# A change to a kernel

A Trainium2 kernel in raw Bass. Each change is traced through the code before it is run; then its result is given, and at the end why.

## The inputs

From the reference program:

~~~python
kernel_name = 'mk_hybrid_d1_jaxref_r8_54b01c'
~~~

The reference program's inputs, by name, type and shape:

~~~text
L0_attn_a_x: float32 [16, 256, 128]
L0_attn_a_Wq: float32 [128, 128]
L0_attn_a_bq: float32 [128]
L0_attn_a_Wk: float32 [128, 128]
L0_attn_a_bk: float32 [128]
L0_attn_a_Wv: float32 [128, 128]
L0_attn_a_bv: float32 [128]
L0_attn_a_Wo: float32 [128, 128]
L0_attn_a_bo: float32 [128]
L0_attn_b_w_attn: float32 [128, 384]
L0_attn_b_b_attn: float32 [384]
L0_attn_b_w_proj: float32 [128, 128]
L0_attn_b_b_proj: float32 [128]
L0_ffn_w_gate: int32 [384, 128]
L0_ffn_w_up: int32 [384, 128]
L0_ffn_w_down: int32 [128, 384]
~~~

## The kernel

This version passes the check below. Parts that the changes do not touch are left out, as marked.

~~~python
from contextlib import ExitStack
import concourse.bass as bass
from concourse import mybir
import numpy as np
F32 = mybir.dt.float32
BF16 = mybir.dt.bfloat16
F32R = mybir.dt.float32r
I32 = mybir.dt.int32
ALU = mybir.AluOpType
ACT = mybir.ActivationFunctionType
AX = mybir.AxisListType
B, T, D, H = 16, 256, 128, 16
HD = D // H
P = 128
# ... lines 15 to 18 left out
SCALE = float(np.float32(1.0) / np.sqrt(np.float32(HD)))
STACKS = 4
PARTS = 3
STACK = PARTS * PARTS * HD
# ... lines 23 to 28 left out
BISECTIONS = 28
W_SCALE = float(np.float32(1.0 / 127.0))
Q = 4
SEM = 16
ITEMS = 2 * B
# ... lines 34 to 39 stand in the diff
WB_COLS = 898
CC = dict(ident=0, cos=128, sin=384, invk=640, seg=896)
CC_COLS = 1152
CO = dict(mask=0, maskT=128, key_rows=256, query_rows=512)
CO_COLS = 768
ONCE = dict(set_v=-14, ones=-31, bulk=-22, sum_bias=20, fold_bias=22, cast_masks=24, cast_weights=40)
# ... lines 46 to 62 left out
def allocate(nc, ctx):
# ... lines 64 to 66 left out
    m.x = sb("x", [P, B * TT, D])
    m.x2 = sb("x2", [P, B * TT, D])
    m.wa = sb("wa", [P, WA_COLS])
# ... lines 70 to 74 left out
    m.cc = sb("cc", [P, CC_COLS])
# ... lines 76 to 82 left out
    m.bias = sb("out_bias", [P, 2, D])
# ... lines 84 to 107 left out
    m.ts = sb("rope_sin_terms", [P, 2, T])
    m.qk = sb("qk", [P, 2, T])
# ... lines 110 to 122 left out
    m.xb = sb("x_plus_bias", [P, TT, D])
    m.z8 = sb("top8", [P, 2, H, TT, 8])
    m.cs = sb("top8_sums", [P, H, TT, 8])
    m.excess = sb("excess", [P, B, H, TT])
# ... lines 127 to 134 left out
    m.z_rows, m.z_work = m.tc, m.ts
    m.banks = ctx.enter_context(nc.psum_tensor("banks", [P, 8, 512], F32))
    m.passed = {e.engine: ctx.enter_context(nc.semaphore(f"passed_{n}"))
                for n, e in (("sp", nc.sync), ("pool", nc.gpsimd), ("dve", nc.vector), ("act", nc.scalar), ("pe", nc.tensor))}
# ... lines 139 to 141 left out
def v_soft(v, tt, first):
    halves = v[:, tt, 0:528].rearrange("p (g x) -> p g x", g=2)[:, :, 0:256]
    return halves.rearrange("p g (e c) -> p g e c", c=32)[:, :, :, first:first + HD]
def v_plain(v, tt):
    groups = v[:, tt, 0:V_ROW].rearrange("p (g x) -> p g x", g=Q)[:, :, 0:128]
    return groups.rearrange("p g (i c) -> p g i c", c=32)[:, :, :, 0:HD]
def is_soft(n):
    return n < B
def wait(eng, s, value):
    if value > 0:
        eng.wait_ge(s, value)
# ... lines 153 to 176 stand in the diff
    if n == ITEMS - 1 and what in EARLIER_LAST:
        nearer = 19 if what == "fxT" else 21
    if n == ITEMS - 2 and what in LATER_LAST_BUT_ONE:
        nearer = 14 if what == "hid0" else 5
    at = AT[what] if is_soft(n) else PLAIN.get(what, AT[what])
    return 16 * n + at - nearer
TURNS = {what: {turn(n, what): n for n in range(ITEMS)} for what in AT}
def due(step, what):
    return TURNS[what].get(step)
def spare_products(step):
    if step in SPARE:
        return SPARE[step]
    return SPARE_SCORES if 0 <= step < SPARE_END and not any(dense_uses(step)) else 0
DENSE_USES = ("q", "k", "v", "fxT", "shift", "gu0", "gu1", "gu2", "xT", "down", "proj")
DENSE_BANKS = (5, 6, 7)
# ... lines 192 to 204 stand in the diff
        eng.sem_inc(m.passed[eng.engine], 1)
    elif value > 0:
        eng.wait_ge(s, value)
class Programs:
    pass
def general_programs(nc, ctx, m, io):
    def sem(name):
        return ctx.enter_context(nc.semaphore(f"g_{name}"))
# ... lines 213 to 221 left out
    q_split = sem("q_split")
    k_split = sem("k_split")
# ... lines 224 to 275 left out
    def sp_program(sp):
        def batch(b):
            wait_apart(m, sp, q_split, b + 1)
            wait_apart(m, sp, k_split, b + 1)
# ... lines 280 to 286 left out
            for rep in range(PARTS):
                rows = slice(rep * PARTS * HD, (rep + 1) * PARTS * HD)
                sp.dma_start(qs[rows, :, :], q_rows[rep * HD:(rep + PARTS) * HD]).then_inc(stack_loaded, SEM)
                sp.dma_start(ks[rows, :, :], k_rows[0:PARTS * HD]).then_inc(stack_loaded, SEM)
            wait_apart(m, sp, dense_free, used(b, "shift") + 1)
# ... lines 292 to 295 left out
        sp.wait_ge(stored, B * SEM)
    def pool_program(pool):
        def split(b, which):
            step, done, store, each = ((q_step, q_split, q_stored, 2 * SEM), (k_step, k_split, k_stored, SEM))[which]
            qk = m.qk[:, which, :]
            wait_apart(m, pool, dense_free, used(b, "q") + 1)
            wait_apart(m, pool, store, b * each)
            pool.tensor_copy(m.parts[:, 0, which, :], qk).then_inc(step, 1)
            wait_apart(m, pool, step, b * 3 + 1)
            pool.tensor_tensor(qk, qk, m.parts[:, 0, which, :], ALU.subtract).then_inc(step, 1)
            wait_apart(m, pool, step, b * 3 + 2)
            pool.tensor_copy(m.parts[:, 1, which, :], qk).then_inc(step, 1)
            wait_apart(m, pool, step, b * 3 + 3)
            pool.tensor_tensor(m.parts[:, 2, which, :], qk, m.parts[:, 1, which, :], ALU.subtract).then_inc(done, 1)
        def batch(b):
            wait_apart(m, pool, var_ready, b * TT + TT)
            pool.tensor_scalar(m.a_ve[:, :], m.a_mv[:, :, 1], EPS, None, ALU.add).then_inc(eps_added, 1)
# ... lines 313 to 332 left out
            pool.tensor_scalar(m.f_ve[:, :], m.f_mv[:, :, 1], EPS, None, ALU.add).then_inc(f_eps, 1)
# ... lines 334 to 336 left out
    def dve_program(dve):
        def bisect_head(b, h):
            wait_apart(m, dve, scores_ready, b * H + (h + 1))
            bank = score_banks[:, h % 2, :]
# ... lines 341 to 383 left out
            dve.tensor_scalar(m.nm[:, 0, h, :], m.z_sum[:, :], -1.0, None, ALU.mult).then_inc(reduced, 1)
        def batch(b):
# ... lines 386 to 391 left out
            for tt in range(TT):
                dve.tensor_scalar(m.a_xhat[:, tt, :], tile(m.x, b, tt), m.a_mv[:, tt, 0:1], m.a_rstd[:, tt:tt + 1],
                                  ALU.subtract, ALU.mult).then_inc(xhat_ready, 1)
            wait_apart(m, dve, dense_full, used(b, "q") + 1)
            dve.tensor_scalar(m.qk[:, 0, :], dense[:, 0:T], w[:, at["bq"]:at["bq"] + 1], SCALE, ALU.add, ALU.mult)
            dve.tensor_scalar(m.qk[:, 1, :], dense[:, T:2 * T], w[:, at["bk"]:at["bk"] + 1], None,
                              ALU.add).then_inc(dense_free, 1)
            wait_apart(m, dve, dense_full, used(b, "v") + 1)
            bv = w[:, at["bv"]:at["bv"] + D].rearrange("p (g i d) -> p g i d", g=Q, d=HD)
            for tt in range(TT):
                ins = dve.tensor_tensor(v_plain(v, tt),
# ... lines 403 to 409 left out
            dve.tensor_tensor(m.x2[:, bass.ds(b * TT, TT), :], dense[:, 0:TT * D].rearrange("p (q d) -> p q d", q=TT),
                              m.xb[:, :, :], ALU.add).then_inc(dense_free, 1)
# ... lines 412 to 418 left out
            for tt in range(TT):
                dve.tensor_scalar(m.f_xhat[:, tt, :], tile(m.x2, b, tt), m.f_mv[:, tt, 0:1], m.f_rstd[:, tt:tt + 1],
                                  ALU.subtract, ALU.mult).then_inc(f_xhat, 1)
            for c in range(NC_H):
                wait_apart(m, dve, f_gate_read, b * NC_H + (c + 1))
                dve.scalar_tensor_tensor(m.t1[:, 0, :], m.th[:, 0, :], 1.0, gate_up_bank[:, T:2 * T], ALU.add,
                                         ALU.mult).then_inc(f_times, 1)
                wait_apart(m, dve, f_times, b * NC_H + (c + 1))
                dve.tensor_tensor(m.hid[:, c, :], m.t1[:, 0, :], m.g05[:, 0, :], ALU.mult).then_inc(f_hidden, 1)
            wait_apart(m, dve, f_down, b + 1)
            dve.tensor_tensor(m.x2[:, bass.ds(b * TT, TT), :], turn_bank[:, 0:TT * D].rearrange("p (q d) -> p q d", q=TT),
                              m.x2[:, bass.ds(b * TT, TT), :], ALU.add).then_inc(f_done, 1)
        batches(dve, batch)
    def act_program(act):
        def batch(b):
            wait_apart(m, act, dense_full, used(b, "xT") + 1)
            act.copy(m.a_xT[:, :], dense[:, 0:T]).then_inc(dense_free, 1)
            wait_apart(m, act, dense_full, used(b, "shift") + 1)
# ... lines 437 to 447 left out
            for c in range(NC_H):
                wait_apart(m, act, f_gate_up, b * NC_H + (c + 1))
                act.activation(m.th[:, 0, :], gate_up_bank[:, 0:T], ACT.Tanh, scale=0.5)
                act.activation(m.g05[:, 0, :], gate_up_bank[:, 0:T], ACT.Copy, scale=0.5).then_inc(f_gate_read, 1)
        batches(act, batch)
    def pe_program(pe):
        def batch(b):
# ... lines 455 to 481 left out
            wait_apart(m, pe, dense_free, used(b, "shift"))
# ... lines 483 to 532 left out
    programs.sp = sp_program
# ... lines 534 to 538 left out
def main_phase(nc, ctx, m, io):
    def sem(name):
        return ctx.enter_context(nc.semaphore(name))
# ... lines 542 to 581 left out
    q_split = sem("q_split")
    k_split = sem("k_split")
# ... lines 584 to 600 left out
    pv_done = sem("pv_done")
    ot_ready = sem("ot_ready")
    ot_stored = sem("ot_stored")
    oc_loaded = sem("oc_loaded")
    den_loaded = sem("den_loaded")
# ... lines 606 to 611 stand in the diff
    hid_ready = sem("hid_ready")
    out_stored = sem("out_stored")
    flag_step = sem("flag_step")
    counted = sem("counted")
    main_done = sem("main_done")
    q_image = nc.dram_tensor("q_image", [5, P, T], BF16, kind="Internal").ap()
    k_image = nc.dram_tensor("k_image", [PARTS, P, T], BF16, kind="Internal").ap()
    o_image = nc.dram_tensor("o_image", [2, Q, 4, HD, T], F32, kind="Internal").ap()
# ... lines 620 to 624 left out
    ident = m.cc[:, CC["ident"]:CC["ident"] + P]
# ... lines 626 to 634 left out
    last_rows = (m.tc[:, 0, :], m.tc[:, 1, :], m.ts[:, 0, :])
    place = number_dense_uses()
    def bank(use, n):
        return m.banks[:, DENSE_BANKS[place[use, n][1]], :]
    def wait_filled(eng, use, n):
        turn, i = place[use, n]
        eng.wait_ge(full[i], turn + 1)
    def wait_freed(eng, use, n):
        turn, i = place[use, n]
        eng.wait_ge(freed[i], turn + 1)
# ... lines 645 to 649 left out
    def frees(ins, use, n):
        ins.then_inc(freed[place[use, n][1]], 1)
    def q_loads(n):
        return 3 * n + max(n - B, 0)
    def weights(n):
        return (m.wa, WA) if is_soft(n) else (m.wb, WB)
    def tiles(x, n):
        b = n % B
        return x[:, b * TT:(b + 1) * TT, :]
    def home(n):
        return m.x if is_soft(n) else m.x2
    general = general_programs(nc, ctx, m, io)
    with nc.Block() as block:
        @block.sync
        def _(sp):
            def store_q(n):
                sp.wait_ge(q_split, n + 1)
# ... lines 667 to 669 left out
                sp.dma_start(q_image[0:3].rearrange("s p t -> p s t"), m.parts[:, :, 0, :]).then_inc(q_stored, SEM)
                sp.dma_start(q_image[3:5].rearrange("s p t -> p s t"), m.parts[:, 0:2, 0, :]).then_inc(q_stored, SEM)
            def store_k(n):
                sp.wait_ge(k_split, n + 1)
                wait(sp, k_loaded, n * (3 * SEM))
# ... lines 675 to 680 stand in the diff
                wait(sp, shifted_ready, (n - STACKS + 1) * H)
                first, last, loaded = (0, H // 2, first_q_loaded) if n == 0 else (0, H, q_loaded)
                for rep in range(PARTS):
                    rows = slice(rep * PARTS * HD, (rep + 1) * PARTS * HD)
                    sp.dma_start(m.qs[r][rows, first:last, :], q_rows[rep * HD:(rep + PARTS) * HD, first:last])\
                      .then_inc(loaded, SEM)
                if not is_soft(n):
                    sp.dma_start(m.qs[r][STACK:SHIFTED, :, :], m.zero_rows[:, :]).then_inc(q_loaded, SEM)
            def load_k(n):
# ... lines 690 to 693 left out
                for rep in range(PARTS):
                    rows = slice(rep * PARTS * HD, (rep + 1) * PARTS * HD)
                    sp.dma_start(m.ks[r][rows, first:last, :], k_rows[0:PARTS * HD, first:last]).then_inc(loaded, SEM)
            def load_other_heads():
                for rep in range(PARTS):
                    rows = slice(rep * PARTS * HD, (rep + 1) * PARTS * HD)
                    sp.dma_start(m.qs[0][rows, H // 2:H, :], q_rows[rep * HD:(rep + PARTS) * HD, H // 2:H])\
                      .then_inc(q_loaded, SEM)
                for rep in range(PARTS):
                    rows = slice(rep * PARTS * HD, (rep + 1) * PARTS * HD)
                    sp.dma_start(m.ks[0][rows, H // 2:H, :], k_rows[0:PARTS * HD, H // 2:H]).then_inc(k_loaded, SEM)
            def load_shift(n):
                wait_freed(sp, "shift", n)
# ... lines 707 to 728 left out
            def load_rden(n):
                sp.wait_ge(rden_stored, (n + 1) * SEM)
                wait(sp, ocn_ready, n)
                src = r_image.rearrange("h (o t) -> h o t", o=1).broadcast_to((H, HD, T))
                sp.dma_start(m.rden[:, :], src).then_inc(rden_loaded, SEM)
            def store_x(n):
                wait_freed(sp, "down", n)
                sp.dma_start(tiles(out_d, n), tiles(m.x2, n)).then_inc(out_stored, SEM)
            sp.dma_start(m.x[:, 0:TT, :], x_d[:, 0:TT, :]).then_inc(x_loaded, SEM)
            sp.dma_start(m.cc[:, 0:CC["cos"]], io["consts"][:, 0:CC["cos"]]).then_inc(ident_loaded, SEM)
            sp.dma_start(m.wa[:, 0:WA["v"]], io["wa"][:, 0:WA["v"]]).then_inc(wqk_loaded, SEM)
            sp.dma_start(m.cc[:, CC["cos"]:CC["invk"]], io["consts"][:, CC["cos"]:CC["invk"]]).then_inc(rope_loaded, SEM)
            sp.dma_start(m.wa[:, WA["v"]:], io["wa"][:, WA["v"]:]).then_inc(wvo_loaded, SEM)
            sp.dma_start(m.x[:, TT:NEAR * TT, :], x_d[:, TT:NEAR * TT, :]).then_inc(x_near_loaded, SEM)
            for step in range(FIRST_STEP, LAST_STEP):
                if step == ONCE["ones"]:
# ... lines 745 to 750 stand in the diff
                    store_out(n)
                if (n := due(step, "store_q")) is not None:
                    store_q(n)
                if (n := due(step, "store_k")) is not None:
                    store_k(n)
                if (n := due(step, "load_q")) is not None:
                    load_q(n)
                if (n := due(step, "load_out")) is not None and is_soft(n):
                    load_out(n)
                if (n := due(step, "load_k")) is not None:
                    load_k(n)
                    if n == 0:
                        load_other_heads()
                if (n := due(step, "store_rden")) is not None and is_soft(n):
                    store_rden(n)
                if (n := due(step, "load_rden")) is not None and is_soft(n):
                    load_rden(n)
                if (n := due(step, "store_x")) is not None and not is_soft(n):
                    store_x(n)
            sp.wait_ge(flag_step, 3)
            redo = sp.value_load(m.redo[0:1, 0:1], min_val=0, max_val=1)
            sp.wait_ge(out_stored, B * SEM)
# ... lines 773 to 776 left out
        def _(pool):
            def rstd_a(n):
                pool.wait_ge(a_var, n * TT + TT)
                pool.tensor_scalar(m.a_neg[:, :], m.a_mv[:, :, 0], -1.0, None, ALU.mult).then_inc(a_rstd, 1)
# ... lines 781 to 784 left out
                pool.tensor_tensor(m.a_bias[:, :], m.a_neg[:, :], m.a_rstd[:, :], ALU.mult).then_inc(a_bias, 1)
            def rstd_f(n):
                pool.wait_ge(f_var, n * TT + TT)
                pool.tensor_scalar(m.f_neg[:, :], m.f_mv[:, :, 0], -1.0, None, ALU.mult).then_inc(f_rstd, 1)
# ... lines 789 to 791 left out
                pool.wait_ge(f_rstd, 2 * n + 2)
                pool.tensor_tensor(m.f_bias[:, :], m.f_neg[:, :], m.f_rstd[:, :], ALU.mult).then_inc(f_bias, 1)
            def split(n, which):
                step, done, stored, each = ((q_step, q_split, q_stored, 2 * SEM), (k_step, k_split, k_stored, SEM))[which]
# ... lines 796 to 802 stand in the diff
                    pool.wait_ge(step, base)
                wait(pool, stored, n * each)
                pool.tensor_copy(high, qk).then_inc(step, 1)
                pool.wait_ge(step, base + 1)
                pool.tensor_tensor(qk, qk, high, ALU.subtract).then_inc(step, 1)
                pool.wait_ge(step, base + 2)
                pool.tensor_copy(middle, qk).then_inc(step, 1)
                pool.wait_ge(step, base + 3)
                pool.tensor_tensor(low, qk, middle, ALU.subtract).then_inc(done, 1)
            def split_shift(n):
                if is_soft(n):
                    pool.wait_ge(reduced, (n + 1) * H)
                else:
                    pool.wait_ge(tau_step, (n - B) * 3 + 3)
                if n > 0:
                    wait_filled(pool, "shift", n - 1)
# ... lines 819 to 827 left out
            def note_excess(n):
                pool.wait_ge(tau_step, (n - B) * 3 + 3)
                pool.tensor_tensor(m.excess[:, n - B, :, :], m.z8[:, n % 2, :, :, 7], m.nm[:, n % STACKS, :, :], ALU.add)\
                    .then_inc(excess_ready, 1)
            def add_bias(n):
# ... lines 833 to 836 left out
                kind = 0 if is_soft(n) else 1
                for tt in range(TT):
                    pool.tensor_tensor(m.xb[:, tt, :], tiles(m.x, n)[:, tt, :], m.bias[:, kind, :], ALU.add)\
                        .then_inc(xb_ready, 1)
            def normalise(n):
# ... lines 842 to 845 left out
                pool.tensor_tensor(m.ocn[:, :], m.oc[:, :], m.rden[:, :], ALU.mult).then_inc(ocn_ready, 1)
            def hidden(n, c):
                wait_freed(pool, f"gu{c}", n)
                if n > 0:
                    wait_filled(pool, "down", n - 1)
                k = (n * NC_H + c) % 3
                pool.tensor_tensor(m.hid[:, c, :], m.t1[:, k, :], m.g05[:, k, :], ALU.mult).then_inc(hid_ready, 1)
# ... lines 853 to 868 left out
            for step in range(FIRST_STEP, LAST_STEP):
# ... lines 870 to 893 left out
                if (n := due(step, "v")) is not None and B <= n < B + STACKS:
# ... lines 895 to 901 left out
        def _(dve):
            def stats_a(n):
# ... lines 904 to 907 left out
                elif is_soft(n):
                    dve.wait_ge(x_rest_loaded[x_piece(n)], SEM)
                else:
                    wait_freed(dve, "down", n - B)
                for tt in range(TT):
                    dve.bn_stats(m.a_stats[:, tt, :], tiles(m.x, n)[:, tt, :]).then_inc(a_stats, 1)
            def aggregate_a(n):
# ... lines 915 to 919 left out
                dve.tensor_scalar(m.a_ve[:, :], m.a_mv[:, :, 1], EPS, None, ALU.add).then_inc(a_eps, 1)
# ... lines 921 to 924 left out
            def aggregate_f(n):
# ... lines 926 to 930 left out
                dve.tensor_scalar(m.f_ve[:, :], m.f_mv[:, :, 1], EPS, None, ALU.add).then_inc(f_eps, 1)
            def rope_cos(n, which, use):
                wait(dve, (q_split, k_split)[which], n)
                if n == 0:
                    dve.wait_ge(rope_loaded, SEM)
                    dve.wait_ge(wqk_loaded, SEM)
                wait_filled(dve, use, n)
# ... lines 938 to 943 stand in the diff
                frees(dve.scalar_tensor_tensor(m.ts[:, which, :], bank(use, n)[:, T:2 * T], m.wa[:, bias:bias + 1],
                                               m.cc[:, CC["sin"]:CC["sin"] + T], ALU.add, ALU.mult), use, n)
            def split_first_k():
                qk = m.qk[:, 1, :]
                high, middle, low = (m.parts[:, s, 1, :] for s in range(PARTS))
                wait_freed(dve, "k", 0)
                dve.tensor_tensor(qk, m.tc[:, 1, :], m.ts[:, 1, :], ALU.add).then_inc(k_step, 1)
                dve.wait_ge(k_step, 1)
                dve.tensor_copy(high, qk).then_inc(k_step, 1)
                dve.wait_ge(k_step, 2)
                dve.tensor_tensor(qk, qk, high, ALU.subtract).then_inc(k_step, 1)
                dve.wait_ge(k_step, 3)
                dve.tensor_copy(middle, qk).then_inc(k_step, 1)
                dve.wait_ge(k_step, 4)
                dve.tensor_tensor(low, qk, middle, ALU.subtract).then_inc(k_split, 1)
            def reduce_head(n, h):
                dve.wait_ge(scores_ready, n * H + (h + 1))
                scores = score_banks[:, h % 2, :]
                if is_soft(n):
                    dve.tensor_reduce(m.nm[:, n % STACKS, h, :], scores.rearrange("p (q k) -> p q k", q=TT), AX.X,
                                      ALU.max, negate=True).then_inc(reduced, 1)
                else:
                    if h == 0:
                        wait(dve, excess_ready, n - B - 1)
# ... lines 968 to 975 left out
            def last_hidden(n, c):
                wait_freed(dve, f"gu{c}", n)
                k = (n * NC_H + c) % 3
                dve.scalar_tensor_tensor(last_rows[c], bank(f"gu{c}", n)[:, 0:T], 0.5 * W_SCALE * W_SCALE, m.t1[:, k, :],
                                         ALU.mult, ALU.mult).then_inc(last_hid_ready, 1)
            def tau(n):
                b = n - B
# ... lines 983 to 986 left out
                dve.tensor_tensor_scan(cs, m.cc[:, CC["seg"]:CC["seg"] + 256], z, 0.0, ALU.mult,
                                       ALU.add).then_inc(tau_step, 1)
                dve.wait_ge(tau_step, b * 3 + 1)
                dve.scalar_tensor_tensor(cs, cs, -1.0, m.cc[:, CC["invk"]:CC["invk"] + 256], ALU.add,
                                         ALU.mult).then_inc(tau_step, 1)
# ... lines 992 to 1009 left out
            def up_times(n, c):
# ... lines 1011 to 1014 left out
                frees(dve.scalar_tensor_tensor(m.t1[:, turn % 3, :], m.th[:, turn % 3, :], 1.0, bank(use, n)[:, T:2 * T],
                                               ALU.add, ALU.mult), use, n)
            def residual_f(n):
                wait_filled(dve, "down", n)
                x = tiles(home(n), n)
                frees(dve.tensor_tensor(x, bank("down", n)[:, 0:TT * D].rearrange("p (q d) -> p q d", q=TT), x, ALU.add),
                      "down", n)
            def cast_masks():
# ... lines 1023 to 1026 left out
                dve.tensor_scalar(m.bq_scaled[:, :], m.wb[:, WB["bq"]:WB["bq"] + 1], SCALE, None,
                                  ALU.mult).then_inc(bq_ready, 1)
            def cast_weights():
                for which, name in enumerate(("key_rows", "query_rows")):
                    dve.tensor_copy(m.mask_rows[:, which, :], m.co[0:MASK_ROWS, CO[name]:CO[name] + T])\
# ... lines 1032 to 1034 left out
                dve.tensor_scalar(m.wf[:, :], m.wf_int[:, :], W_SCALE, None, ALU.mult).then_inc(dequantised, 1)
            def fold_bias():
                dve.wait_ge(bias_summed, 1)
                dve.tensor_tensor(m.bias[:, 0, :], out_bank[:, 0:D], m.wa[:, WA["bo"]:WA["bo"] + D],
                                  ALU.add).then_inc(bias_ready, 1)
                dve.tensor_tensor(m.bias[:, 1, :], out_bank[:, D:2 * D], m.wb[:, WB["bo"]:WB["bo"] + D],
                                  ALU.add).then_inc(bias_ready, 1)
            for step in range(FIRST_STEP, LAST_STEP):
# ... lines 1043 to 1054 left out
                if (n := due(step, "residual")) is not None:
                    residual(n)
                if (n := due(step, "f_bn")) is not None:
                    stats_f(n)
                if (n := due(step, "f_aggr")) is not None:
# ... lines 1060 to 1072 stand in the diff
                if (n := due(step, "invert")) is not None and is_soft(n):
                    invert(n)
                if (n := due(step, "a_bn")) is not None:
                    stats_a(n)
                if (n := due(step, "a_aggr")) is not None:
# ... lines 1078 to 1085 left out
                if (n := due(step, "f_residual")) is not None:
# ... lines 1087 to 1090 left out
                if step == FLAG["found"]:
                    dve.wait_ge(excess_ready, B)
# ... lines 1093 to 1104 left out
        def _(act):
            def take_xT(n):
# ... lines 1107 to 1109 left out
                frees(act.copy(m.a_xT[:, :], bank("xT", n)[:, 0:T]), "xT", n)
            def take_qk(n):
                wait(act, q_split, n)
                wait(act, k_split, n)
                if n == B:
                    act.wait_ge(bq_ready, 1)
                wait_filled(act, "q", n)
# ... lines 1117 to 1122 stand in the diff
                    wait_filled(act, "xT", n - 1)
                for tt in range(TT):
                    act.activation(m.a_xhat[:, tt, :], tiles(m.x, n)[:, tt, :], ACT.Identity, bias=m.a_bias[:, tt:tt + 1],
                                   scale=m.a_rstd[:, tt:tt + 1]).then_inc(a_xhat, 1)
            def norm_f(n):
# ... lines 1128 to 1130 left out
                for tt in range(TT):
                    act.activation(m.f_xhat[:, tt, :], tiles(home(n), n)[:, tt, :], ACT.Identity, bias=m.f_bias[:, tt:tt + 1],
                                   scale=m.f_rstd[:, tt:tt + 1]).then_inc(f_xhat, 1)
            def take_v(n):
# ... lines 1135 to 1137 left out
                if B <= n < B + STACKS:
                    act.wait_ge(v_cleared, n - B + 1)
                wait_filled(act, "v", n)
                v = m.v[n % STACKS]
                for tt in range(TT):
                    src = bank("v", n)[:, tt * D:(tt + 1) * D]
                    if is_soft(n):
                        ins = act.copy(v_soft(v, tt, 0), src.rearrange("p (g e d) -> p g e d", g=2, d=HD))
                    else:
                        ins = act.copy(v_plain(v, tt), src.rearrange("p (g i d) -> p g i d", g=Q, d=HD))
                frees(ins, "v", n)
            def take_shift(n):
                wait(act, shift_rows, n * SEM)
                wait_filled(act, "shift", n)
                rows = bank("shift", n)[0:PARTS * H, :].bitcast(BF16)
                frees(act.copy(m.nmT[:, :], rows[:, 0:T]), "shift", n)
            def probs(n, j):
# ... lines 1155 to 1157 left out
                size = 2 * T if is_soft(n) else T + P
                act.activation(m.pt[:, (n * Q + g) % GROUPS, i, 0:size], shifted_bank(n, j)[:, 0:size],
                               ACT.Exp if is_soft(n) else ACT.Relu,
                               scale=SCALE if is_soft(n) else 1.0).then_inc(probs_ready, 1)
            def take_out(n):
                act.wait_ge(pv_done, n * Q + Q)
                if is_soft(n):
                    wait(act, ot_stored, n * (2 * SEM))
                    act.copy(m.ot[:, :, :], out_bank.rearrange("p (g t) -> p g t", g=2)).then_inc(ot_ready, 1)
                else:
                    if n >= B + 2:
                        wait_filled(act, "proj", n - 2)
                    act.copy(m.ob[:, n % 2, :], out_bank[:, 0:T]).then_inc(ot_ready, 1)
            def take_fxT(n):
# ... lines 1172 to 1174 left out
                act.copy(m.f_high[:, :], bank("fxT", n)[:, 0:T]).then_inc(f_high, 1)
            def gate(n, c):
# ... lines 1177 to 1179 left out
                src = bank(f"gu{c}", n)[:, 0:T]
                ins = act.activation(m.th[:, turn % 3, :], src, ACT.Tanh, scale=0.5 * W_SCALE)
                if n < ITEMS - 1:
                    ins = act.activation(m.g05[:, turn % 3, :], src, ACT.Copy, scale=0.5 * W_SCALE * W_SCALE)
                ins.then_inc(gate_read, 1)
            def load_mask_rows(r, which):
                stack = (m.ks, m.qs)[which][r]
                act.wait_ge(mask_rows_cast, 2)
                for first, end in MASK_PIECES:
                    rows = m.mask_rows[first:end, which, :].rearrange("c (o t) -> c o t", o=1)
                    act.dma_start(stack[SHIFTED + first:SHIFTED + end, :, :], rows.broadcast_to((end - first, H, T)))\
                      .then_inc(mask_rows_loaded, SEM)
            def load_weights():
                act.dma_start(m.wb[:, :], io["wb"]).then_inc(wb_loaded, SEM)
                act.dma_start(m.cc[:, CC["invk"]:], io["consts"][:, CC["invk"]:CC_COLS]).then_inc(masks_loaded, SEM)
                act.dma_start(m.co[:, :], io["consts"][:, CC_COLS:]).then_inc(masks_loaded, SEM)
                act.dma_start(m.wf_int[:, :], io["wf"]).then_inc(wf_loaded, SEM)
            for step in range(FIRST_STEP, LAST_STEP):
# ... lines 1198 to 1203 left out
                n, j = divmod(step - 5 * H, H)
                if 0 <= n < 2 * STACKS and j == 13:
                    load_mask_rows(*divmod(n, 2))
                if (n := due(step, "take_out")) is not None:
# ... lines 1208 to 1213 stand in the diff
                    take_fxT(n)
                if (n := due(step, "shift")) is not None:
                    take_shift(n)
                if (n := due(step, "xT")) is not None:
# ... lines 1218 to 1221 left out
                if (n := due(step, "a_norm")) is not None:
# ... lines 1223 to 1234 left out
        def _(pe):
            def transpose_x(n):
# ... lines 1237 to 1240 left out
                for tt in range(TT):
                    ins = pe.transpose(bank("xT", n)[:, tt * P:(tt + 1) * P], m.a_xhat[:, tt, :], ident)
                fills(ins, "xT", n)
            def project(n, use):
                w, at = weights(n)
                if n == 0:
                    pe.wait_ge(wqk_loaded, SEM)
                if n == B:
                    pe.wait_ge(wb_loaded, SEM)
# ... lines 1250 to 1256 stand in the diff
                fills(ins, use, n)
            def project_v(n):
                w, at = weights(n)
                if n == 0:
                    pe.wait_ge(wvo_loaded, SEM)
                wait_for_turn(pe, "v", n)
                for tt in range(TT):
                    ins = pe.matmul(bank("v", n)[:, tt * D:(tt + 1) * D], m.a_xT[:, tt * P:(tt + 1) * P],
                                    w[:, at["v"]:at["v"] + D], start=True, stop=True)
                fills(ins, "v", n)
            def transpose_shift(n):
                pe.wait_ge(shift_split, n + 1)
                wait_for_turn(pe, "shift", n)
                rows = bank("shift", n).bitcast(BF16)
# ... lines 1271 to 1273 left out
                fills(ins, "shift", n)
            def project_out(n):
                w, at = weights(n)
                if is_soft(n):
# ... lines 1278 to 1280 left out
                src = m.ocn if is_soft(n) else m.ob[:, n % 2, :]
                wait_for_turn(pe, "proj", n)
                for tt in range(TT):
                    ins = pe.matmul(bank("proj", n)[:, tt * D:(tt + 1) * D], src[:, tt * P:(tt + 1) * P],
                                    w[:, at["o"]:at["o"] + D], start=True, stop=True)
                fills(ins, "proj", n)
            def transpose_fx(n):
                pe.wait_ge(f_xhat, n * TT + TT)
                wait_for_turn(pe, "fxT", n)
                for tt in range(TT):
                    ins = pe.transpose(bank("fxT", n)[:, tt * P:(tt + 1) * P], m.f_xhat[:, tt, :], ident)
                fills(ins, "fxT", n)
            def gate_and_up(n, c):
# ... lines 1294 to 1299 left out
                for at, w in ((0, gate_w), (T, up_w)):
                    out = bank(use, n)[:, at:at + T]
# ... lines 1302 to 1304 left out
            def down(n):
# ... lines 1306 to 1308 left out
                wait_for_turn(pe, "down", n)
# ... lines 1310 to 1314 left out
            def last_down(n):
                wait_for_turn(pe, "down", n)
# ... lines 1317 to 1417 left out
            for step in range(FIRST_STEP, LAST_STEP):
# ... lines 1419 to 1425 left out
                for use, n in dense_uses(step):
# ... lines 1427 to 1438 left out
                    elif use == "down" and n < ITEMS - 1:
                        down(n)
                    elif use == "down":
# ... lines 1442 to 1450 left out
                if 0 <= n < B and g % Q == 0:
# ... lines 1452 to 1455 left out
                if B <= n < ITEMS and g % (2 * Q) == 0:
# ... lines 1457 to 1472 left out
def causal_rows():
    f32 = np.float32
    keys, queries = np.zeros((MASK_ROWS, P), f32), np.zeros((MASK_ROWS, P), f32)
    for row in range(MASK_ROWS):
        first = REST + 2 * row
        keys[row, first], keys[row, first + 1] = f32(2.0 ** -43), f32(2.0 ** 43)
# ... lines 1479 to 1484 stand in the diff
    once = c[:, CC_COLS:]
    c[:, CC["ident"]:CC["ident"] + P] = np.eye(P, dtype=f32)
    inv = f32(1.0) / f32(10000.0) ** (np.arange(0, HD, 2, dtype=f32) / f32(HD))
    freqs = np.arange(T, dtype=f32)[:, None] * inv[None, :]
# ... lines 1489 to 1496 stand in the diff
    c[:, CC["invk"]:CC["invk"] + 256] = np.tile(f32(1.0) / np.arange(1, 9, dtype=f32), 32)
    key_rows, query_rows = causal_rows()
    once[0:MASK_ROWS, CO["key_rows"]:CO["key_rows"] + T] = np.tile(key_rows, TT)
    once[0:MASK_ROWS, CO["query_rows"]:CO["query_rows"] + T] = np.tile(query_rows, TT)
    c[:, CC["seg"]:CC["seg"] + 256] = np.tile(np.arange(8) > 0, 32)
    return c
def kernel(**inputs):
    import concourse.bacc as _bacc
# ... lines 1505 to 1511 stand in the diff
        return np.broadcast_to(v, (P, D))
# ... lines 1513 to 1521 stand in the diff
        wat[:, 0:D][:, dm], wat[:, D:2 * D][:, dm], wat[:, 2 * D:], a["L0_attn_b_w_proj"][plain_rows],
        bat[0:D][dm, None], bat[D:2 * D][dm, None], spread(bat[2 * D:]), columns(bat[2 * D:][plain_rows]),
        spread(a["L0_attn_b_b_proj"])], axis=1)
    wf = np.concatenate([
        a["L0_ffn_w_gate"].T, a["L0_ffn_w_up"].T,
        a["L0_ffn_w_down"].T.reshape(NC_H, P, D).transpose(1, 0, 2).reshape(P, HIDDEN)], axis=1)
    arrays = {"x": a["L0_attn_a_x"], "wa": wa, "wb": wb, "wf": wf, "consts": shape_constants()}
    arrays = {n: np.ascontiguousarray(v) for n, v in arrays.items()}
# ... lines 1530 to 1532 left out
    io["out"] = nc.dram_tensor("out_0", (B, T, D), F32, kind="ExternalOutput").ap()
# ... lines 1534 to 1536 left out
~~~

## The check

Each version is built for the chip and then run in the instruction-level simulator with its race detector on. The run must end, and the outputs must be finite and agree with the reference within bounds. A version can fail by a data race, a semaphore race, a deadlock, NaN or inf, wrong values, a read of memory that it has not written, or a refusal by the build. The simulator fills memory that was never written with NaN and refuses most reads of bytes that still belong to an earlier tile. The race detector takes semaphore waits and drains, with what follows from them, as order. Queue order serves between TensorE's matmuls and transposes, except in the row-tile case below; on another engine it does not order a compute instruction's write after an earlier compute instruction's read, whatever the distance. It also counts as data races, when nothing orders them, two engines on one PSUM bank and 32-partition quadrant, reads included; two matmuls from different row tiles of one tiling mode into one bank and quadrant; and two Pool instructions in which different Q7 cores both read or both write the same 16 partitions, the cores being counted from each operand's start partition. A wait on an engine's compute instruction covers its earlier compute instructions. Most reads of SBUF or PSUM bytes last written under another tensor's name are refused, padding included.

## Change 1, to the kernel above

~~~diff
--- before.py
+++ after.py
@@ -34,6 +34,7 @@
 V_ROW = 544
 NEAR = 3
 GROUPS = 3
+TURNED_BY_PE = 2
 WA = dict(q=0, qs=128, k=256, ks=384, bq=512, bqs=513, bk=514, bks=515, v=516, o=644, bvc=772, bo=900)
 WA_COLS = 1028
 WB = dict(q=0, k=128, v=256, o=384, bq=512, bk=513, bv=514, bvc=642, bo=770)
@@ -153,24 +154,28 @@
 FIRST_STEP = -32
 LAST_STEP = 16 * (ITEMS - 1) + 96
 AT = dict(a_bn=-29, a_aggr=-28, a_rstd=-27, a_norm=-24, xT=-23, q=-21, k=-18, v=-17,
-          cos_q=-21, sin_q=-21, cos_k=-18, sin_k=-18, take_v=-13,
-          split_q=-18, split_k=-16, store_q=-15, store_k=-12, load_q=-12, load_k=-8,
+          cos_q=-20, sin_q=-21, cos_k=-20, sin_k=-18, take_v=-13, swap=-20,
+          split_q=-17, split_k=-15, store_q=-14, store_k=-10, load_q=-11, load_k=-7,
           tau=16, shift_split_soft=17, shift_split_plain=18, excess=20, shift=23, load_shift=24,
           pass2=30, pv=36, pv_pairs=40, take_out=49, store_out=50, load_out=53, invert=57, store_rden=57, load_rden=60,
           xb=66, normalise=65, proj=71, residual=72, f_bn=72, f_aggr=73, f_rstd=75, f_norm=76,
           fxT=78, gu0=82, gu1=84, gu2=86, up0=83, up1=84, up2=87, hid0=85, hid1=87, hid2=89,
-          down=91, f_residual=92, store_x=92)
-PLAIN = dict(a_bn=-30, a_norm=-25, v=-16, take_v=-14, store_k=-13, load_q=-13, shift_split_plain=20, shift=22,
-             load_shift=23, load_rden=61, xb=67, f_aggr=72, up1=85, hid1=89, down=92)
+          down=93, f_residual=94, store_x=92)
+PLAIN = dict(a_bn=-30, a_norm=-25, v=-16, take_v=-14, split_q=-18, split_k=-16, store_q=-15, store_k=-13, load_q=-13,
+             load_k=-8, shift_split_plain=20, shift=22,
+             load_shift=23, load_rden=61, xb=67, f_aggr=72, up1=85, hid1=89, down=92, f_residual=92)
 LATE = ("xb", "proj", "residual", "f_bn", "f_aggr", "f_rstd", "f_norm", "fxT", "gu0", "gu1", "gu2", "up0", "up1", "up2",
         "hid0", "hid1", "hid2", "down", "f_residual", "store_x")
 EARLIER_LAST = ("xb", "proj", "residual", "f_bn", "f_aggr", "f_rstd", "f_norm", "fxT")
 LATER_LAST_BUT_ONE = ("hid0", "down", "f_residual", "store_x")
 FLAG = {"found": 16 * (ITEMS - 1) + 49, "counted": 16 * (ITEMS - 1) + 54, "noted": 16 * (ITEMS - 1) + 58}
+FIRST = dict(cos_q=-21, cos_k=-18, split_q=-18, split_k=-16, store_q=-15, store_k=-12, load_q=-12, load_k=-8)
 SECOND = dict(a_bn=-17, a_aggr=-17, a_rstd=-17, a_norm=-16, xT=-15, q=-14, cos_q=-14, sin_q=-14,
               k=-13, cos_k=-13, sin_k=-13, v=-10, take_v=-9, split_q=-13, split_k=-12, store_q=-7, load_q=-5,
               store_k=-5, load_k=-2)
 def turn(n, what):
+    if n == 0 and what in FIRST:
+        return FIRST[what]
     if n == 1 and what in SECOND:
         return SECOND[what]
     nearer = min(16, 8 * (n - B + 1)) if n >= B and what in LATE else 0
@@ -192,13 +197,15 @@
 def dense_uses(step):
     for use in DENSE_USES:
         n = due(step, use)
-        if n is not None and (use != "k" or is_soft(n)):
+        if n is not None and (use != "k" or n < TURNED_BY_PE):
             yield use, n
 def number_dense_uses():
     order = [u for step in range(FIRST_STEP, LAST_STEP) for u in dense_uses(step)]
     return {u: divmod(i, len(DENSE_BANKS)) for i, u in enumerate(order)}
 def q_steps(n):
-    return 4 * min(n, B) + 3 * max(n - B, 0)
+    return 4 * min(n, TURNED_BY_PE) + 5 * max(min(n, B) - TURNED_BY_PE, 0) + 3 * max(n - B, 0)
+def is_swapped(n):
+    return TURNED_BY_PE <= n < B
 def wait_apart(m, eng, s, value):
     if not isinstance(value, int):
         eng.wait_ge(s, value)
@@ -606,6 +613,8 @@
     rden_ready = sem("rden_ready")
     rden_stored = sem("rden_stored")
     rden_loaded = sem("rden_loaded")
+    raw_ready = sem("raw_ready")
+    swapped = sem("swapped")
     ocn_ready = sem("ocn_ready")
     xb_ready = sem("xb_ready")
     gate_read = sem("gate_read")
@@ -675,6 +684,13 @@
                 if n == 1:
                     sp.wait_ge(first_k_loaded, PARTS * SEM)
                 sp.dma_start(k_image.rearrange("s p t -> p s t"), m.parts[:, :, 1, :]).then_inc(k_stored, SEM)
+            def swap_halves(n):
+                sp.wait_ge(raw_ready, n - TURNED_BY_PE + 1)
+                sp.wait_ge(q_split, n)
+                sp.wait_ge(k_split, n)
+                half = P // 2
+                sp.dma_start(m.ts[0:half, :, :], m.qk[half:P, :, :]).then_inc(swapped, SEM)
+                sp.dma_start(m.ts[half:P, :, :], m.qk[0:half, :, :]).then_inc(swapped, SEM)
             def load_q(n):
                 r = n % STACKS
                 sp.wait_ge(q_stored, (n + 1) * (2 * SEM))
@@ -745,6 +761,8 @@
                     sp.wait_ge(ones_set, 2)
                     for r in range(STACKS):
                         sp.dma_start(m.ks[r][STACK:SHIFTED, :, :], m.one_rows[:, :]).then_inc(ones_rows, SEM)
+                if (n := due(step, "swap")) is not None and is_swapped(n):
+                    swap_halves(n)
                 if (n := due(step, "load_shift")) is not None:
                     load_shift(n)
                 if (n := due(step, "store_out")) is not None and is_soft(n):
@@ -796,7 +814,13 @@
                 base = q_steps(n)
                 qk = m.qk[:, which, :]
                 high, middle, low = (m.parts[:, s, which, :] for s in range(PARTS))
-                wait_freed(pool, "k" if which and is_soft(n) else "q", n)
+                wait_freed(pool, "k" if which and n < TURNED_BY_PE else "q", n)
+                if is_swapped(n):
+                    pool.wait_ge(swapped, (n - TURNED_BY_PE + 1) * (2 * SEM))
+                    pool.tensor_tensor(m.ts[:, which, :], m.ts[:, which, :], m.cc[:, CC["sin"]:CC["sin"] + T],
+                                       ALU.mult).then_inc(step, 1)
+                    base += 1
+                    pool.wait_ge(step, base)
                 if is_soft(n):
                     pool.tensor_tensor(qk, m.tc[:, which, :], m.ts[:, which, :], ALU.add).then_inc(step, 1)
                     base += 1
@@ -938,6 +962,16 @@
                 bias = WA["b" + use]
                 dve.scalar_tensor_tensor(m.tc[:, which, :], bank(use, n)[:, 0:T], m.wa[:, bias:bias + 1],
                                          m.cc[:, CC["cos"]:CC["cos"] + T], ALU.add, ALU.mult)
+            def rope_cos_both(n):
+                dve.wait_ge(q_split, n)
+                dve.wait_ge(k_split, n)
+                wait_filled(dve, "q", n)
+                dve.wait_ge(raw_ready, n - TURNED_BY_PE + 1)
+                for which, name in enumerate(("bq", "bk")):
+                    ins = dve.scalar_tensor_tensor(m.tc[:, which, :], bank("q", n)[:, which * T:(which + 1) * T],
+                                                   m.wa[:, WA[name]:WA[name] + 1],
+                                                   m.cc[:, CC["cos"]:CC["cos"] + T], ALU.add, ALU.mult)
+                frees(ins, "q", n)
             def rope_sin(n, which, use):
                 wait_filled(dve, use, n)
                 bias = WA["b" + use + "s"]
@@ -1060,13 +1094,15 @@
                     aggregate_f(n)
                 if (n := due(step, "tau")) is not None and not is_soft(n):
                     tau(n)
-                if (n := due(step, "cos_q")) is not None and is_soft(n):
+                if (n := due(step, "cos_q")) is not None and is_swapped(n):
+                    rope_cos_both(n)
+                if (n := due(step, "cos_q")) is not None and n < TURNED_BY_PE:
                     rope_cos(n, 0, "q")
-                if (n := due(step, "sin_q")) is not None and is_soft(n):
+                if (n := due(step, "sin_q")) is not None and n < TURNED_BY_PE:
                     rope_sin(n, 0, "q")
-                if (n := due(step, "cos_k")) is not None and is_soft(n):
+                if (n := due(step, "cos_k")) is not None and n < TURNED_BY_PE:
                     rope_cos(n, 1, "k")
-                if (n := due(step, "sin_k")) is not None and is_soft(n):
+                if (n := due(step, "sin_k")) is not None and n < TURNED_BY_PE:
                     rope_sin(n, 1, "k")
                     if n == 0:
                         split_first_k()
@@ -1117,6 +1153,14 @@
                 act.activation(m.qk[:, 0, :], bank("q", n)[:, 0:T], ACT.Identity, bias=m.bq_scaled[:, :], scale=SCALE)
                 frees(act.activation(m.qk[:, 1, :], bank("q", n)[:, T:2 * T], ACT.Identity,
                                      bias=m.wb[:, WB["bk"]:WB["bk"] + 1], scale=1.0), "q", n)
+            def take_raw(n):
+                act.wait_ge(q_split, n)
+                act.wait_ge(k_split, n)
+                wait_filled(act, "q", n)
+                for which, name in enumerate(("bq", "bk")):
+                    ins = act.activation(m.qk[:, which, :], bank("q", n)[:, which * T:(which + 1) * T], ACT.Identity,
+                                         bias=m.wa[:, WA[name]:WA[name] + 1], scale=1.0)
+                ins.then_inc(raw_ready, 1)
             def norm_a(n):
                 act.wait_ge(a_bias, n + 1)
                 if n > 0:
@@ -1208,6 +1252,8 @@
                     take_out(n)
                 if (n := due(step, "q")) is not None and not is_soft(n):
                     take_qk(n)
+                if (n := due(step, "q")) is not None and is_swapped(n):
+                    take_raw(n)
                 if (n := due(step, "take_v")) is not None:
                     take_v(n)
                 if (n := due(step, "fxT")) is not None:
@@ -1250,7 +1296,7 @@
                 if use == "q":
                     wait_freed(pe, "xT", n)
                 wait_for_turn(pe, use, n)
-                names = (use, use + "s") if is_soft(n) else ("q", "k")
+                names = (use, use + "s") if n < TURNED_BY_PE else ("q", "k")
                 for i, name in enumerate(names):
                     ins = pe.matmul(bank(use, n)[:, i * T:(i + 1) * T], w[:, at[name]:at[name] + P], m.a_xT[:, :],
                                     start=True, stop=True)
@@ -1479,6 +1525,8 @@
         queries[row, 0:first] = f32(-2.0 ** 83)
         queries[row, first] = f32(-2.0 ** -3)
     return keys, queries
+def rotary_rows():
+    return np.concatenate([np.arange(0, HD, 2), np.arange(1, HD, 2)])
 def shape_constants():
     f32 = np.float32
     c = np.zeros((P, CC_COLS + CO_COLS), f32)
@@ -1489,8 +1537,9 @@
     emb = np.concatenate([freqs, freqs], axis=-1)
     cos, sin = np.cos(emb).astype(f32).T, np.sin(emb).astype(f32).T
     sign = np.where(np.arange(HD) % 2 == 0, f32(-1.0), f32(1.0))[:, None]
-    c[:, CC["cos"]:CC["cos"] + T] = np.repeat(cos, H, axis=0)
-    c[:, CC["sin"]:CC["sin"] + T] = np.repeat(sin * sign, H, axis=0)
+    order = rotary_rows()
+    c[:, CC["cos"]:CC["cos"] + T] = np.repeat(cos[order], H, axis=0)
+    c[:, CC["sin"]:CC["sin"] + T] = np.repeat((sin * sign)[order], H, axis=0)
     q, k = np.arange(P)[:, None], np.arange(P)[None, :]
     once[:, CO["mask"]:CO["mask"] + P] = np.where(k > q, f32(NEG), f32(0.0))
     once[:, CO["maskT"]:CO["maskT"] + P] = np.where(q > k, f32(NEG), f32(0.0))
@@ -1505,7 +1554,9 @@
     from concourse.bass_utils import run_bass_kernel_spmd as _run
     a = {n: np.asarray(v) for n, v in inputs.items()}
     dm = np.arange(D).reshape(H, HD).T.reshape(-1)
-    dms = np.arange(D).reshape(H, HD)[:, np.arange(HD) ^ 1].T.reshape(-1)
+    order = rotary_rows()
+    dmr = np.arange(D).reshape(H, HD)[:, order].T.reshape(-1)
+    dms = np.arange(D).reshape(H, HD)[:, order ^ 1].T.reshape(-1)
     soft_rows = np.arange(D)
     plain_rows = np.arange(D).reshape(Q, Q, HD).transpose(1, 0, 2).reshape(-1)
     def spread(v):
@@ -1513,9 +1564,9 @@
     def columns(v):
         return np.broadcast_to(v[:, None], (P, D))
     wa = np.concatenate([
-        a["L0_attn_a_Wq"].T[:, dm], a["L0_attn_a_Wq"].T[:, dms], a["L0_attn_a_Wk"].T[:, dm],
-        a["L0_attn_a_Wk"].T[:, dms], a["L0_attn_a_bq"][dm, None], a["L0_attn_a_bq"][dms, None],
-        a["L0_attn_a_bk"][dm, None], a["L0_attn_a_bk"][dms, None], a["L0_attn_a_Wv"].T, a["L0_attn_a_Wo"].T[soft_rows],
+        a["L0_attn_a_Wq"].T[:, dmr], a["L0_attn_a_Wq"].T[:, dms], a["L0_attn_a_Wk"].T[:, dmr],
+        a["L0_attn_a_Wk"].T[:, dms], a["L0_attn_a_bq"][dmr, None], a["L0_attn_a_bq"][dms, None],
+        a["L0_attn_a_bk"][dmr, None], a["L0_attn_a_bk"][dms, None], a["L0_attn_a_Wv"].T, a["L0_attn_a_Wo"].T[soft_rows],
         columns(a["L0_attn_a_bv"][soft_rows]), spread(a["L0_attn_a_bo"])], axis=1)
     wat, bat = a["L0_attn_b_w_attn"], a["L0_attn_b_b_attn"]
     wb = np.concatenate([
~~~

### Trace

1. The diff, hunk by hunk.
- `TURNED_BY_PE = 2`.
- `AT`, `PLAIN`, new `FIRST`: soft `split_q` -17, `split_k` -15, `store_q` -14, `store_k` -10, `load_q` -11, `load_k` -7, `cos_q` -20, `swap` -20, `down` 93, `f_residual` 94. Item 0 and plain items keep their old steps.
- `dense_uses`: use "k" only for n < 2; `q_steps` counts 5 for items 2..15; `is_swapped`.
- Semaphores `raw_ready`, `swapped`.
- SP `swap_halves`: two DMAs, `m.qk` halves into `m.ts`.
- Pool `split`: waits on `swapped`, multiplies `m.ts` by sin.
- DVE `rope_cos_both`: reads bank "q", writes `m.tc`, frees "q".
- ACT `take_raw`: bank "q" into `m.qk`.
- PE `project`: names ("q", "k") for n ≥ 2.
- Host: `rotary_rows` reorders cos, sin, Wq, Wk, bq, bk.

2. Is the arithmetic kept? `order` = [0,2,4,6,1,3,5,7]. Row j·16+h of `dmr` holds dimension order[j] of head h. Rows 0..63 hold even dimensions, rows 64..127 odd ones. Row r and row r+64 hold order[j] and order[j]+1, which is `order ^ 1`. The half swap therefore yields the rows of `dms`, bias included, since `take_raw` adds `bq`/`bk` before the swap. Sin and cos follow the same `order`. q and k are permuted alike, so each head's dot product is unchanged. For n = 2..15, the products with `WA["q"]`=0 and `WA["k"]`=256 fill columns 0:256 and 256:512, 512 fp32, one bank. The values match.

3. Can ACT and DVE meet on bank "q"? The Trainium skill, page "PSUM — Partial Sum Buffer", states that two engines on one bank and quadrant collide, reads included. `rope_cos_both` holds `dve.wait_ge(raw_ready, n - TURNED_BY_PE + 1)`; for n=2 that is 1, raised by the second activation of `take_raw(2)`, covering the first. DVE's `frees(ins, "q", n)` comes after, so the next PE fill follows both readers. Each "q" use is freed once: `rope_sin` for n<2, `rope_cos_both` for 2..15, `take_qk` for 16..31.

4. Who orders `take_raw`'s write of `m.qk`? It waits `q_split ≥ n`, `k_split ≥ n`, raised by the last instruction reading `qk` in `split(n-1)`. The swap DMA of n-1 also read `m.qk`; `split(n-1)` waited `swapped` before those increments. For `take_qk(16)`, the waits on 16 close the same pair against item 15.

5. The swap's write of `m.ts`. The last earlier readers are the adds in `split(n-1, 0)` and `split(n-1, 1)`, covered by `sp.wait_ge(q_split, n)` and `k_split`. For n=2 the writer `rope_sin(1)` precedes `split(1)` through `wait_freed`. Inside `split(n)`, Pool's write `pool.tensor_tensor(qk, m.tc, m.ts, add)` overwrites the DMA's source only after `swapped` and a step wait. All Pool operands start at partition 0, so no cores cross. `m.tc` is ready through `wait_freed(pool, "q", n)`, freed by the second DVE write.

6. Is `swapped` a semaphore race? The Trainium skill, page "DMA: Bandwidth & Descriptors", warns that DMAs in flight on one semaphore can fill each other's count. Waits: n=2 at 32, n=8 at 224, n=15 at 448, always both DMAs together. `swap_halves(n+1)` waits `q_split` and `k_split ≥ n+1`, raised after both of Pool's waits for item n. No later increment can precede a wait.

7. `q_steps`. Item 2: base 8; multiply makes 9, add 10, copy 11, subtract 12, copy 13; `q_steps(3)` = 8+5 = 13. Item 15: base 8+65 = 73, ends at 78; `q_steps(16)` = 8+70 = 78. Item 16 ends at 81 = `q_steps(17)`. `split_first_k` gives `k_step` 4, `split(1,1)` 8. The counts agree for both step semaphores.

8. Queue order of the new waits, item n=2..15, relative to 16n: PE "q" -21, ACT `take_raw` -21, SP swap -20, DVE -20, Pool -17 and -15. Their waits on n-1 splits point to -33 and -31. Item 2: `take_raw` at 11, `split(1)` at -13 and -12. Item 1's `load_k` at -2 precedes `store_k(2)` at 22; generally `store_k(n)` at 16n-10 follows `load_k(n-1)` at 16n-23. Item 15 `load_q` 229, `load_k` 233; item 16 `store_q` 241, `store_k` 243. Every producer sits at an earlier step, or at the same step on another engine.

9. Bank rotation after removing "k". `place` is recomputed and `wait_for_turn` (lines 645-649, left out) gates each fill. Fills per 16 steps, soft steady state, mod 16: gu0 2, gu1 4, gu2 6, shift 7, proj 7, xT 9, q 11, down 13, fxT 14, v 15. "proj" is handled in lines left out. With three banks, a use waits for the third before it. v(n) at 15 waits q(n) freed at DVE step 12; fxT at 14 waits xT at 9; down at 13 waits shift at 7; gu0 at 18 waits down, freed by `f_residual` at 14; gu1 at 20 waits fxT; gu2 at 22 waits `take_v` at 19. Each free stands earlier in step order.

10. Does moving `down`/`f_residual` break a consumer? `stats_a(n)` for plain n waits `wait_freed(dve, "down", n - B)` on DVE itself: `a_bn(16)` at 226, `f_residual(0)` at 94; `a_bn(31)` at 466, `f_residual(15)` at 334. `hidden(n+1, 0)` at 16n+101 waits down(n) filled at 16n+93. At the boundary, item 16 moves 8 nearer: gu0 330, gu1 332, hid0 333, down(15) 333, gu2 334, xb(16) 315. `hidden(16,0)` at 333 waits PE's down(15) at 333, which needs hid2(15) at 329, earlier on Pool. Use order there: q(22) 331, gu1(16) 332, xT none, down(15) 333 waits gu0(16), freed by `up0` at 331; gu2(16) 334 waits q(22); fxT(17) at 334 precedes gu2 in `DENSE_USES` and waits q(22), so gu2(16) waits gu1(16), freed by up1 at 333. That corrects the previous pairing, and no cycle appears. `store_x` serves plain items, whose `f_residual` stays 92.

11. Later stack loads. `load_q(n)` 16n-11 and `load_k(n)` 16n-7 still precede step 16n. `load_q` waits `shifted_ready` of item n-4, whose pass2 ends near 16n-19. The score waits are left out. On SP the swap stands first in its step and waits only on step -21 work.

12. Other users of `m.ts`/`m.tc`: `z_rows`, `z_work` and `last_rows`. `split(15,1)` is at 225. The last swap is item 15. Two new semaphores are a small growth. SBUF-to-SBUF DMAs of [64, 2, 256] fp32 are contiguous, with partitions on dim 0, and both DVE SBUF inputs start at partition 0.

13. Weighing. No fault was found in the printed lines. The riskiest new access is the swap DMA writing `m.ts` and reading `m.qk`; it is closed by `sp.wait_ge(q_split, n)`, `sp.wait_ge(k_split, n)` and `raw_ready` before, and `pool.wait_ge(swapped, ...)` after. The remaining risk is a deadlock or race from the retimed steps in the omitted loop bodies. The forecast is a pass.

Verdict before the run: it passes the check (chance of passing: 77 in 100).

### Result

The version passed the check. It also gave the right result on a Trainium2 chip.

## Why change 1 passed

A near version failed with a data race:

~~~text
PsumBankConflict: PSUM bank conflict (core 0): DVE READ(banks) and the earlier Activation READ(banks) both use PSUM bank 5, partitions 0-31, and nothing orders them: the earlier instruction is Activation instruction #21 and engine DVE is only synchronized with Activation instructions through #19.
Prior Instruction I-7723 : ACT Activation out=[dt.float32@qk_set+256:[[512, 128], [1, 256]]] in=[dt.float32@banks_set+2816:[[4096, 128], [1, 256]], dt.float32@wa_set+514:[[1028, 128], [1, 1]], 1, 0] func=ActivationFunctionType.Identity  update:S[raw_ready]++1
[cut]
~~~

From that version to this one:

~~~diff
--- before.py
+++ after.py
@@ -967,7 +967,6 @@
                 dve.wait_ge(k_split, n)
                 wait_filled(dve, "q", n)
+                dve.wait_ge(raw_ready, n - TURNED_BY_PE + 1)
                 for which, name in enumerate(("bq", "bk")):
-                    if which:
-                        dve.wait_ge(raw_ready, n - TURNED_BY_PE + 1)
                     ins = dve.scalar_tensor_tensor(m.tc[:, which, :], bank("q", n)[:, which * T:(which + 1) * T],
                                                    m.wa[:, WA[name]:WA[name] + 1],
~~~

The weak spot is PSUM bank "q" for items 2 to 15. The change gives it two readers: ACT in `take_raw` and DVE in `rope_cos_both`. Both are released by the same `wait_filled(..., "q", n)`.

The Trainium skill, page "PSUM — Partial Sum Buffer", gives the rule, and the message agrees: two engines on one bank and quadrant collide, reads against reads included, even on disjoint columns.

`dve.wait_ge(raw_ready, n - TURNED_BY_PE + 1)` stands before the loop, so both DVE reads follow `ins.then_inc(raw_ready, 1)`. That increment sits on ACT's second activation and covers the first.

The near version put the wait under `if which:`, so the DVE read of columns 0:256 had no order against ACT. The message's prior instruction I-7723 reads `banks_set+2816` (5·512+256: bank 5, columns 256:512), takes bias `wa_set+514` (`bk`) and updates `raw_ready`. It is the second activation of `take_raw`. The DVE instruction is cut from the message; the `which` = 1 read waits on the increment that I-7723 itself raises, so the differing lines leave only the `which` = 0 read unordered. The near version on a chip: not run.

The swap DMAs are ordered by SP's waits on `raw_ready`, `q_split` and `k_split`, and by Pool's wait on `swapped` at full multiples of 32.

The trace in hindsight. Step 3 decided it, quoting the `raw_ready` wait; step 13 ranked the swap DMA as riskier.

False steps:
- Step 1, "Item 0 ... keep their old steps": its `down` moves 91→93 and `f_residual` 92→94.
- Step 9, "down at 13 waits shift at 7": "proj" is in `DENSE_USES` and follows "shift", so the third use before down is proj.
- Step 10, "gu2(16) 334 waits q(22)": fxT(17) comes first at step 334, so gu2(16) waits gu1(16); the step corrects this itself.
- Step 11, "waits only on step -21 work": the swap also waits `q_split` and `k_split`, raised at 16n-33 and 16n-31 (at -13 and -12 for n = 2).

Steps 9 to 12 rested on left-out lines (`wait_for_turn`, score waits). The pass shows no deadlock or detected race from the retiming, and the chip run gave right values.

To carry over. When a change gives a PSUM bank a second reading engine, check that the wait ordering the two engines stands before the later engine's first access to that bank, even where the two read different columns.
